# A change to a kernel

A Trainium2 kernel in raw Bass. Each change is traced through the code before it is run; then its result is given, and at the end why.

## The inputs

From the reference program:

~~~python
kernel_name = 'mk_seq_preln_d1_jaxref_r8_ccb9d7'
~~~

The reference program's inputs, by name, type and shape:

~~~text
L0_attn_x: float32 [4, 256, 256]
L0_attn_wq: float32 [2048, 256]
L0_attn_wk: float32 [512, 256]
L0_attn_wv: float32 [512, 256]
L0_attn_wo: float32 [256, 2048]
L0_ffn_W1: float32 [1024, 256]
L0_ffn_W2: float32 [256, 1024]
L0_ffn_W3: float32 [1024, 256]
~~~

## The kernel

This version passes the check below.

~~~python
from contextlib import ExitStack
import numpy as np
import concourse.bass as bass
from concourse import mybir
F32 = mybir.dt.float32
F32R = mybir.dt.float32r
ALU = mybir.AluOpType
ACT = mybir.ActivationFunctionType
P = 128
D = 256
KD = D // P
SEQ = 256
NSEQ = 4
HALVES = 2
TOK = NSEQ * SEQ // HALVES
BH = TOK // SEQ
TT = TOK // P
HEADS = 16
KVH = 4
PAIRS = HEADS // 2
PPG = PAIRS // KVH
HID = 1024
HT = HID // P
EPS = 1e-5
UNITS = HALVES * PAIRS
CH = 1024
AT_K, AT_V, AT_Q, AT_O = 0, CH, 2 * CH, 6 * CH
W_COLS = 10 * CH
AT_W2 = AT_K
AT_FF = AT_Q
CHUNKS = [("wk", 0, AT_K), ("wq", 0, AT_Q), ("wv", 0, AT_V), ("wq", 1, AT_Q + CH), ("wo", 0, AT_O),
          ("wq", 2, AT_Q + 2 * CH), ("wo", 1, AT_O + CH), ("wq", 3, AT_Q + 3 * CH), ("wo", 2, AT_O + 2 * CH),
          ("wo", 3, AT_O + 3 * CH),
          ("w1", 0, AT_FF), ("w3", 0, AT_FF + CH), ("w1", 1, AT_FF + 2 * CH), ("w3", 1, AT_FF + 3 * CH),
          ("w2", 0, AT_W2), ("w2", 1, AT_W2 + CH)]
CHUNK_NO = {(w, i): n for n, (w, i, _) in enumerate(CHUNKS)}
SLOTS = 3
FIRST_CHUNKS = 5
START = ([("X", 0, k) for k in range(KD)] + [("K", 0, 0), ("Q", 0, 0), ("V", 0, 0), ("Q", 0, 1), ("V", 0, 1),
          ("Q", 0, 2), ("V", 0, 2), ("Q", 0, 3), ("V", 0, 3)])
def queries(u):
    c, p = divmod(u + 2, PAIRS)
    return [("Q", c, 2 * p), ("Q", c, 2 * p + 1)] if u + 2 < UNITS else []
def key(u):
    c, p = divmod(u + 2, PAIRS)
    return [("K", c, p // PPG)] if u + 2 < UNITS and p % PPG == 0 else []
def values(u):
    return [("V", 1, t) for t in range(TT)] if u == PAIRS else []
def turned(u):
    c, p = divmod(u, PAIRS)
    return [("X", c + 1, k) for k in range(KD)] if p == PAIRS - 3 else []
def unit_chunk(u):
    if u < PAIRS:
        return FIRST_CHUNKS + u if FIRST_CHUNKS + u < CHUNK_NO[("w1", 0)] else None
    return {9: CHUNK_NO[("w1", 0)], 11: CHUNK_NO[("w3", 0)],
            12: CHUNK_NO[("w1", 1)], 13: CHUNK_NO[("w3", 1)]}.get(u)
def projected(u):
    return values(u)[:2] + key(u) + queries(u) + values(u)[2:] + turned(u)
LIN = START + [i for u in range(UNITS) for i in projected(u)]
LIN_NO = {item: n for n, item in enumerate(LIN)}
ROPE = [i for i in LIN if i[0] in "KQ"]
ROPE_NO = {item: n for n, item in enumerate(ROPE)}
V_NO = {item: n for n, item in enumerate(i for i in LIN if i[0] == "V")}
X_NO = {item: n for n, item in enumerate(i for i in LIN if i[0] == "X")}
S_FIRST0, S_SECOND, S_FIRST1 = range(3)
S_OF_SEQ = (S_FIRST0, S_FIRST1)
LIN_BANKS, S_BANKS = 3, 2
def p_slot(u, s):
    return S_SECOND + 2 * (u % 2) if s == S_SECOND else s
W2_TILES = 4
def build(nc, x, wk, wv, wq, wo, w1, w3, w2, cos, sin, decay, ident, hadamard, out):
    dram = {"wk": wk, "wv": wv, "wq": wq, "wo": wo, "w1": w1, "w3": w3, "w2": w2}
    with ExitStack() as ctx:
        def sb(name, shape, dt=F32):
            return ctx.enter_context(nc.sbuf_tensor(name, shape, dt))
        def sem(name):
            return ctx.enter_context(nc.semaphore(name))
        w_hi = sb("w_hi", [P, W_COLS], F32R)
        w_lo = sb("w_lo", [P, W_COLS], F32R)
        w_raw = sb("w_raw", [P, SLOTS, CH])
        x_sb = sb("x_sb", [P, HALVES * TT, D])
        xn = sb("xn", [P, TT, D])
        xt_hi = sb("xt_hi", [P, KD, TOK], F32R)
        xt_lo = sb("xt_lo", [P, KD, TOK], F32R)
        k_hi = sb("k_hi", [P, 2, TOK], F32R)
        k_lo = sb("k_lo", [P, 2, TOK], F32R)
        v_hid = sb("v_hid", [P, 2, TT * KVH * P], F32R)
        q_hid = sb("q_hid", [P, 2, 2 * 2 * TOK], F32R)
        rope_a = sb("rope_a", [P, 2, TOK])
        rope_b = sb("rope_b", [P, 2, TOK])
        qk = sb("qk", [P, 2, TOK])
        p_hi = sb("p_hi", [P, 4, TOK], F32R)
        p_lo = sb("p_lo", [P, 4, TOK], F32R)
        o_hi = sb("o_hi", [P, BH, 2, SEQ], F32R)
        o_lo = sb("o_lo", [P, BH, 2, SEQ], F32R)
        cos_sb = sb("cos_sb", [P, SEQ])
        sin_sb = sb("sin_sb", [P, SEQ])
        decay_sb = sb("decay_sb", [P, HEADS, SEQ])
        ident_sb = sb("ident_sb", [P, P])
        had_raw = sb("had_raw", [P, P])
        had = sb("had", [P, P], F32R)
        stats = sb("stats", [P, TT, 6])
        mean_var = sb("mean_var", [P, TT, 2])
        var_eps = sb("var_eps", [P, TT])
        rstd = sb("rstd", [P, TT])
        shift = sb("shift", [P, TT])
        minus_half = sb("minus_half", [P, TT])
        bank = [ctx.enter_context(nc.psum_tensor(f"bank{i}", [P, 512], F32)) for i in range(8)]
        s_bank = bank[LIN_BANKS:LIN_BANKS + S_BANKS]
        o_bank = bank[5]
        y_bank = bank[6:8]
        up_bank = (bank[0:2], bank[2:4])
        t_bank = bank[4:6]
        down_bank = (bank[6], bank[7], bank[4], bank[5])
        v_hi = v_hid[:, 0, :].rearrange("p (t g e) -> p t g e", t=TT, g=KVH)
        v_lo = v_hid[:, 1, :].rearrange("p (t g e) -> p t g e", t=TT, g=KVH)
        q_hi = q_hid[:, 0, :].rearrange("p (s h t) -> p s h t", s=2, h=2)
        q_lo = q_hid[:, 1, :].rearrange("p (s h t) -> p s h t", s=2, h=2)
        hid_hi = v_hid[:, :, :].rearrange("p a (h t) -> p (a h) t", t=TOK)
        hid_lo = q_hid[:, :, :].rearrange("p a (h t) -> p (a h) t", t=TOK)
        xn_flat = xn[:, :, :].rearrange("p t d -> p (t d)")
        x_loaded = [sem(f"x_loaded{i}") for i in range(NSEQ)]
        tables_loaded = sem("tables_loaded")
        decay_loaded = [sem(f"decay_loaded{i}") for i in range(4)]
        had_loaded = sem("had_loaded")
        w_loaded = [sem(f"w_loaded{s}") for s in range(SLOTS)]
        stored = sem("stored")
        w_hi_done, w_lo_done, had_done = sem("w_hi_done"), sem("w_lo_done"), sem("had_done")
        stats_done, mv_done, eps_done = sem("stats_done"), sem("mv_done"), sem("eps_done")
        half_set, rstd_done, xn_done = sem("half_set"), sem("rstd_done"), sem("xn_done")
        shift_done = sem("shift_done")
        lin_full, lin_free = sem("lin_full"), sem("lin_free")
        x_hi_done, v_hi_done = sem("x_hi_done"), sem("v_hi_done")
        swapped, rope_parts, rope_sum = sem("swapped"), sem("rope_parts"), sem("rope_sum")
        rope_hi, rope_lo = sem("rope_hi"), sem("rope_lo")
        s_full, mask_done, p_hi_done = sem("s_full"), sem("mask_done"), sem("p_hi_done")
        p_lo_done = sem("p_lo_done")
        o_full, o_hi_done, o_lo_done = sem("o_full"), sem("o_hi_done"), sem("o_lo_done")
        y_full, x2_done = sem("y_full"), sem("x2_done")
        up_full, silu_done, hid_done = sem("up_full"), sem("silu_done"), sem("hid_done")
        hid_hi_done, hid_lo_done = sem("hid_hi_done"), sem("hid_lo_done")
        fly_done, w2_hi_done, w2_lo_done = sem("fly_done"), sem("w2_hi_done"), sem("w2_lo_done")
        t_full, t_hi_done, t_free = sem("t_full"), sem("t_hi_done"), sem("t_free")
        down_full, out_done = sem("down_full"), sem("out_done")
        block = ctx.enter_context(nc.Block())
        def lin_bank(n):
            return bank[n] if n < len(bank) else bank[(n - len(bank)) % LIN_BANKS]
        def score_bank(u, s):
            return s_bank[(3 * u + s) % S_BANKS]
        def rope_dst(item):
            kind, _, n = item
            if kind == "K":
                return k_hi[:, n % 2, :], k_lo[:, n % 2, :]
            return q_hi[:, n // 2 % 2, n % 2, :], q_lo[:, n // 2 % 2, n % 2, :]
        def w2_part(w, m):
            return w[:, AT_W2 + m * 512:AT_W2 + (m + 1) * 512]
        def w2_tile(w, h):
            return w[:, AT_W2:AT_W2 + 2 * CH].rearrange("p (c a d) -> p c a d", c=2, a=HT)[:, :, h, :]
        @block.sync
        def _(sp):
            def load_chunk(n):
                if n >= SLOTS:
                    sp.wait_ge(w_lo_done, n - SLOTS + 1)
                w, i, _ = CHUNKS[n]
                sp.dma_start(w_raw[:, n % SLOTS, :], dram[w][i]).then_inc(w_loaded[n % SLOTS], 16)
            def load_x(c):
                for i in range(BH * c, BH * (c + 1)):
                    sp.dma_start(x_sb[:, 2 * i:2 * i + 2, :], x[i]).then_inc(x_loaded[i], 16)
            def load_decay(i):
                sp.dma_start(decay_sb[:, 4 * i:4 * i + 4, :], decay[i]).then_inc(decay_loaded[i], 16)
            load_x(0)
            for n in range(3):
                load_chunk(n)
            load_chunk(3)
            load_decay(0)
            load_chunk(4)
            load_decay(1)
            load_x(1)
            load_chunk(5)
            load_decay(2)
            load_decay(3)
            sp.dma_start(had_raw[:], hadamard).then_inc(had_loaded, 16)
            for n in range(6, len(CHUNKS)):
                load_chunk(n)
            for n in range(HALVES * TT):
                sp.wait_ge(out_done, n + 1)
                sp.dma_start(out[n], x_sb[:, n, :]).then_inc(stored, 16)
            sp.wait_ge(stored, 16 * HALVES * TT)
        @block.tensor
        def _(pe):
            def product(o, a_hi, a_lo, b_hi, b_lo, first, last, shared=False):
                pe.matmul(o, a_hi, b_hi, start=first, stop=False, skip_group_check=shared)
                pe.matmul(o, a_hi, b_lo, start=False, stop=False, skip_group_check=shared)
                return pe.matmul(o, a_lo, b_hi, start=False, stop=last, skip_group_check=shared)
            def lin_wait(item):
                n = LIN_NO[item]
                if n >= len(bank):
                    pe.wait_ge(lin_free, (n - LIN_BANKS if n >= len(bank) + LIN_BANKS else n - len(bank)) + 1)
                return lin_bank(n)
            def transpose_norm(dst, full, i, k):
                for t in range(TT):
                    pe.wait_ge(xn_done, TT * i + t + 1)
                    last = pe.transpose(dst[:, t * P:(t + 1) * P], xn[:, t, k * P:(k + 1) * P], ident_sb[:])
                last.then_inc(full, 1)
            def turn(i, k):
                transpose_norm(lin_wait(("X", i, k)), lin_full, i, k)
            def project(item):
                kind, c, h = item
                o = lin_wait(item)
                chunk = ("wk", 0) if kind == "K" else ("wq", h // 4)
                pe.wait_ge(w_lo_done, CHUNK_NO[chunk] + 1)
                at = (AT_K if kind == "K" else AT_Q) + h * KD * P
                for k in range(KD):
                    pe.wait_ge(lin_free, LIN_NO[("X", c, k)] + 1)
                    a = slice(at + k * P, at + (k + 1) * P)
                    last = product(o[:], w_hi[:, a], w_lo[:, a], xt_hi[:, k, :], xt_lo[:, k, :],
                                   k == 0, k == KD - 1)
                last.then_inc(lin_full, 1)
            def project_values(c, t):
                o = lin_wait(("V", c, t))
                pe.wait_ge(lin_free, LIN_NO[("X", c, KD - 1)] + 1)
                pe.wait_ge(w_lo_done, CHUNK_NO[("wv", 0)] + 1)
                for k in range(KD):
                    a, b = slice(t * P, (t + 1) * P), slice(AT_V + k * 512, AT_V + (k + 1) * 512)
                    last = product(o[:], xt_hi[:, k, a], xt_lo[:, k, a], w_hi[:, b], w_lo[:, b],
                                   k == 0, k == KD - 1)
                last.then_inc(lin_full, 1)
            def scores(u, s):
                c, p = divmod(u, PAIRS)
                ks, qs = p // PPG % 2, p % 2
                needed = max(ROPE_NO[("Q", c, 2 * p + 1)], ROPE_NO[("K", c, p // PPG)])
                pe.wait_ge(rope_lo, needed + 1)
                n, o = 3 * u + s, score_bank(u, s)
                if n >= S_BANKS:
                    pe.wait_ge(p_lo_done, n - S_BANKS + 1)
                if s == S_SECOND:
                    for b in range(BH):
                        a = slice(b * SEQ + P, (b + 1) * SEQ)
                        last = product(o[:, b * 256:(b + 1) * 256], k_hi[:, ks, a], k_lo[:, ks, a],
                                       q_hi[:, qs, :, a], q_lo[:, qs, :, a], True, True)
                else:
                    b = S_OF_SEQ.index(s)
                    a, i = slice(b * SEQ, b * SEQ + P), slice(b * SEQ, (b + 1) * SEQ)
                    last = product(o[:], k_hi[:, ks, a], k_lo[:, ks, a],
                                   q_hi[:, qs, :, i], q_lo[:, qs, :, i], True, True)
                last.then_inc(s_full, 1)
            def attend(u, b):
                c, p = divmod(u, PAIRS)
                g = p // PPG
                pe.wait_ge(p_lo_done, 3 * u + (S_FIRST1 if b else S_SECOND) + 1)
                pe.wait_ge(lin_free, LIN_NO[("V", c, 2 * b + 1)] + 1)
                if 2 * u + b:
                    pe.wait_ge(o_lo_done, 2 * u + b)
                s, second_slot = S_OF_SEQ[b], p_slot(u, S_SECOND)
                product(o_bank[:], v_hi[:, 2 * b, g, :], v_lo[:, 2 * b, g, :], p_hi[:, s, :], p_lo[:, s, :],
                        True, False)
                second = o_bank[:].rearrange("p (h t) -> p h t", h=2)[:, :, P:SEQ]
                a = slice(b * 256, (b + 1) * 256)
                product(second, v_hi[:, 2 * b + 1, g, :], v_lo[:, 2 * b + 1, g, :],
                        p_hi[:, second_slot, a], p_lo[:, second_slot, a], False, True).then_inc(o_full, 1)
            def project_out(u, b):
                c, p = divmod(u, PAIRS)
                pe.wait_ge(o_lo_done, 2 * u + b + 1)
                pe.wait_ge(w_lo_done, CHUNK_NO[("wo", p // 2)] + 1)
                if c and p == 0:
                    pe.wait_ge(x2_done, BH * (c - 1) + b + 1)
                for h in range(2):
                    w = slice(AT_O + (2 * p + h) * D, AT_O + (2 * p + h + 1) * D)
                    for t in range(2):
                        a = slice(t * P, (t + 1) * P)
                        last = product(y_bank[b][:, t * D:(t + 1) * D], o_hi[:, b, h, a], o_lo[:, b, h, a],
                                       w_hi[:, w], w_lo[:, w], p == 0 and h == 0 and t == 0,
                                       p == PAIRS - 1 and h == 1 and t == 1, shared=True)
                if p == PAIRS - 1:
                    last.then_inc(y_full, 1)
            def up(c, h):
                n = c * HT + h
                pe.wait_ge(w_lo_done, CHUNK_NO[("w3", h // 4)] + 1)
                if n == 0:
                    pe.wait_ge(lin_free, len(LIN))
                if n == 1:
                    pe.wait_ge(p_lo_done, 3 * UNITS - 1)
                if n >= 2:
                    pe.wait_ge(hid_done, n - 1)
                if c and h == 0:
                    pe.wait_ge(t_free, W2_TILES + KD)
                for j in range(2):
                    at = AT_FF + (h // 4 * 2 + j) * CH + h % 4 * KD * P
                    for k in range(KD):
                        a = slice(at + k * P, at + (k + 1) * P)
                        last = product(up_bank[n % 2][j][:], w_hi[:, a], w_lo[:, a], xt_hi[:, k, :], xt_lo[:, k, :],
                                       k == 0, k == KD - 1)
                last.then_inc(up_full, 1)
            def transform(m):
                pe.wait_ge(w2_lo_done, m // 2 + 1)
                if m == 0:
                    pe.wait_ge(had_done, 1)
                    pe.wait_ge(p_lo_done, 3 * UNITS)
                elif m == 1:
                    pe.wait_ge(o_lo_done, 2 * UNITS)
                else:
                    pe.wait_ge(t_free, m - 1)
                pe.matmul(t_bank[m % 2][:], had[:], w2_part(w_hi, m), start=True, stop=False)
                pe.matmul(t_bank[m % 2][:], had[:], w2_part(w_lo, m), start=False, stop=True).then_inc(t_full, 1)
            def down(c, h, tiles):
                pe.wait_ge(hid_lo_done, c * HT + h + 1)
                for t in tiles:
                    if h == 0 and c:
                        pe.wait_ge(out_done, t + 1)
                    elif h == 0 and t == 0:
                        pe.wait_ge(x2_done, HALVES * BH)
                        pe.wait_ge(t_free, W2_TILES)
                    elif h == 0 and t == 2:
                        pe.wait_ge(t_free, W2_TILES + KD)
                    a = slice(t * P, (t + 1) * P)
                    last = product(down_bank[t][:, 0:D], hid_hi[:, h, a], hid_lo[:, h, a],
                                   w2_tile(w_hi, h), w2_tile(w_lo, h), h == 0, h == HT - 1)
                    if h == HT - 1:
                        last.then_inc(down_full, 1)
            def fill(items):
                for item in items:
                    if item[0] == "X":
                        turn(*item[1:])
                    elif item[0] == "V":
                        project_values(*item[1:])
                    else:
                        project(item)
            pe.wait_ge(tables_loaded, 48)
            fill(START)
            for u in range(UNITS + 1):
                if u < UNITS:
                    scores(u, S_FIRST0)
                    scores(u, S_SECOND)
                if u == UNITS:
                    up(0, 2)
                if u > 1:
                    project_out(u - 2, 1)
                if u:
                    attend(u - 1, 1)
                if u < UNITS:
                    fill(values(u)[:2] + key(u) + queries(u)[:1])
                    scores(u, S_FIRST1)
                    fill(queries(u)[1:] + values(u)[2:])
                if u:
                    project_out(u - 1, 0)
                if u in (UNITS - 2, UNITS - 1):
                    up(0, u - UNITS + 2)
                if u < UNITS:
                    attend(u, 0)
                    fill(turned(u))
            up(0, 3)
            project_out(UNITS - 1, 1)
            for h in range(4, HT):
                up(0, h)
                if h in (4, 6):
                    transform(h - 4)
                    transform(h - 3)
            for k in range(KD):
                pe.wait_ge(t_free, W2_TILES - KD + k + 1)
                transpose_norm(t_bank[k], t_full, 3, k)
            for tiles in ((0, 1), (2, 3)):
                for h in range(HT):
                    down(0, h, tiles)
            for h in range(HT + 3):
                if h < HT:
                    up(1, h)
                if h >= 3:
                    down(1, h - 3, range(TT))
        @block.scalar
        def _(act):
            def high_weights(n):
                _, _, at = CHUNKS[n]
                act.wait_ge(w_loaded[n % SLOTS], 16 * (n // SLOTS + 1))
                if n >= CHUNK_NO[("w1", 0)]:
                    i = (at - AT_Q) // CH
                    act.wait_ge(lin_full, LIN_NO[("Q", 1, 4 * i + 3)] + 1)
                act.activation(w_hi[:, at:at + CH], w_raw[:, n % SLOTS, :], ACT.Copy).then_inc(w_hi_done, 1)
            def high_x(i, k):
                n = LIN_NO[("X", i, k)]
                act.wait_ge(lin_full, n + 1)
                act.activation(xt_hi[:, k, :], lin_bank(n)[:], ACT.Copy).then_inc(x_hi_done, 1)
            def norm_apply(i, tiles):
                half = i % HALVES
                act.wait_ge(shift_done, i)
                act.wait_ge(lin_full, LIN_NO[("X", i - 1, KD - 1)] + 1)
                for t in tiles:
                    act.activation(xn[:, t, :], x_sb[:, half * TT + t, :], ACT.Identity, bias=shift[:, t:t + 1],
                                   scale=rstd[:, t:t + 1]).then_inc(xn_done, 1)
            def high_v(c, t):
                n = LIN_NO[("V", c, t)]
                act.wait_ge(lin_full, n + 1)
                act.activation(v_hi[:, t, :, :].rearrange("p g e -> p (g e)"), lin_bank(n)[:],
                               ACT.Copy).then_inc(v_hi_done, 1)
            def swap(item):
                n, r = LIN_NO[item], ROPE_NO[item]
                act.wait_ge(lin_full, n + 1)
                if r >= 2:
                    act.wait_ge(rope_sum, r - 1)
                h = P // 2
                act.activation(rope_b[0:h, r % 2, :], lin_bank(n)[h:P], ACT.Copy)
                act.activation(rope_b[h:P, r % 2, :], lin_bank(n)[0:h], ACT.Copy).then_inc(swapped, 1)
            def high_rope(item):
                r = ROPE_NO[item]
                act.wait_ge(rope_sum, r + 1)
                act.activation(rope_dst(item)[0], qk[:, r % 2, :], ACT.Copy).then_inc(rope_hi, 1)
            def high_p(u, s):
                n = 3 * u + s
                act.wait_ge(mask_done, n + 1)
                act.activation(p_hi[:, p_slot(u, s), :], score_bank(u, s)[:], ACT.Copy).then_inc(p_hi_done, 1)
            def high_o(u, b):
                act.wait_ge(o_full, 2 * u + b + 1)
                act.activation(o_hi[:, b, :, :].rearrange("p h t -> p (h t)"), o_bank[:],
                               ACT.Copy).then_inc(o_hi_done, 1)
            def silu(n):
                act.wait_ge(up_full, n + 1)
                if n >= 2:
                    act.wait_ge(hid_done, n - 1)
                act.activation(rope_a[:, n % 2, :], up_bank[n % 2][0][:], ACT.Silu).then_inc(silu_done, 1)
            def high_hid(n):
                act.wait_ge(hid_done, n + 1)
                if n < 4:
                    act.wait_ge(o_full, 2 * UNITS - 1 + n // 2)
                act.activation(hid_hi[:, n % HT, :], rope_b[:, n % 2, :], ACT.Copy).then_inc(hid_hi_done, 1)
            def high_w2(dc):
                _, _, at = CHUNKS[CHUNK_NO[("w2", dc)]]
                act.wait_ge(fly_done, 3 * (dc + 1))
                act.activation(w_hi[:, at:at + CH], xn_flat, ACT.Copy).then_inc(w2_hi_done, 1)
            def high_t(m):
                act.wait_ge(t_full, m + 1)
                dst = w2_part(w_hi, m) if m < W2_TILES else xt_hi[:, m - W2_TILES, :]
                act.activation(dst, t_bank[m % 2][:], ACT.Copy).then_inc(t_hi_done, 1)
            def fill(*lists):
                for items in lists:
                    for item in items:
                        if item[0] == "X":
                            high_x(*item[1:])
                        elif item[0] == "V":
                            high_v(*item[1:])
                        else:
                            swap(item)
            act.dma_start(ident_sb[:], ident).then_inc(tables_loaded, 16)
            act.dma_start(cos_sb[:], cos).then_inc(tables_loaded, 16)
            act.dma_start(sin_sb[:], sin).then_inc(tables_loaded, 16)
            high_weights(0)
            high_x(0, 0)
            high_x(0, 1)
            high_weights(1)
            high_weights(2)
            high_weights(3)
            swap(("K", 0, 0))
            swap(("Q", 0, 0))
            high_v(0, 0)
            high_rope(("K", 0, 0))
            swap(("Q", 0, 1))
            high_v(0, 1)
            high_rope(("Q", 0, 0))
            swap(("Q", 0, 2))
            high_v(0, 2)
            high_rope(("Q", 0, 1))
            swap(("Q", 0, 3))
            high_v(0, 3)
            high_rope(("Q", 0, 2))
            high_p(0, S_FIRST0)
            high_rope(("Q", 0, 3))
            high_p(0, S_SECOND)
            high_weights(4)
            for u in range(UNITS):
                k, q, v = key(u), queries(u), values(u)
                late = queries(u - 1)[1:] if u else []
                if u:
                    fill(turned(u - 1))
                    high_p(u, S_FIRST0)
                    for item in late:
                        high_rope(item)
                    high_p(u, S_SECOND)
                    high_o(u - 1, 1)
                fill(v[:2] + k + q[:1])
                high_p(u, S_FIRST1)
                for item in k:
                    high_rope(item)
                fill(q[1:])
                for item in q[:1]:
                    high_rope(item)
                fill(v[2:])
                if u in (UNITS - 2, UNITS - 1):
                    silu(u - UNITS + 2)
                high_o(u, 0)
                if unit_chunk(u) is not None:
                    high_weights(unit_chunk(u))
                if u % PAIRS == 4:
                    norm_apply(u // PAIRS + 1, range(TT))
            high_hid(0)
            high_hid(1)
            high_w2(0)
            silu(2)
            high_o(UNITS - 1, 1)
            high_hid(2)
            act.wait_ge(had_loaded, 16)
            act.activation(had[:], had_raw[:], ACT.Copy).then_inc(had_done, 1)
            silu(3)
            high_hid(3)
            high_w2(1)
            for n in range(4, HALVES * HT):
                silu(n)
                if n == 6:
                    high_t(2)
                    high_t(3)
                high_hid(n)
                if n == 4:
                    high_t(0)
                    high_t(1)
                if n == 7:
                    high_t(4)
                    high_t(5)
        @block.gpsimd
        def _(pool):
            def inverse_deviation(i):
                pool.wait_ge(eps_done, i + 1)
                pool.tensor_tensor(rstd[:], var_eps[:], minus_half[:], ALU.pow).then_inc(rstd_done, 1)
            def rope_add(item):
                r = ROPE_NO[item]
                pool.wait_ge(rope_parts, r + 1)
                if r >= 2:
                    pool.wait_ge(rope_lo, r - 1)
                pool.tensor_tensor(qk[:, r % 2, :], rope_a[:, r % 2, :], rope_b[:, r % 2, :],
                                   ALU.add).then_inc(rope_sum, 1)
            def low_rope(item):
                r = ROPE_NO[item]
                hi, lo = rope_dst(item)
                pool.wait_ge(rope_hi, r + 1)
                pool.tensor_tensor(lo, qk[:, r % 2, :], hi.bitcast(F32), ALU.subtract).then_inc(rope_lo, 1)
            def low_weights(n):
                _, _, at = CHUNKS[n]
                pool.wait_ge(w_hi_done, n + 1)
                pool.tensor_tensor(w_lo[:, at:at + CH], w_raw[:, n % SLOTS, :], w_hi[:, at:at + CH].bitcast(F32),
                                   ALU.subtract).then_inc(w_lo_done, 1)
            def butterfly(dc, step):
                n = CHUNK_NO[("w2", dc)]
                if step:
                    pool.wait_ge(fly_done, 3 * dc + step)
                else:
                    pool.wait_ge(w_loaded[n % SLOTS], 16 * (n // SLOTS + 1))
                    if dc:
                        pool.wait_ge(w2_lo_done, dc)
                    else:
                        pool.wait_ge(lin_full, LIN_NO[("X", 2, KD - 1)] + 1)
                src, dst = w_raw[:, n % SLOTS, :], xn_flat
                if step == 1:
                    src, dst = dst, src
                s, d = (a.rearrange("p (m two r) -> p m two r", m=1 << step, two=2) for a in (src, dst))
                pool.tensor_tensor(d[:, :, 0, :], s[:, :, 0, :], s[:, :, 1, :], ALU.add)
                pool.tensor_tensor(d[:, :, 1, :], s[:, :, 0, :], s[:, :, 1, :], ALU.subtract).then_inc(fly_done, 1)
            pool.memset(minus_half[:], -0.5).then_inc(half_set, 1)
            pool.wait_ge(half_set, 1)
            inverse_deviation(0)
            rope_add(("K", 0, 0))
            rope_add(("Q", 0, 0))
            low_rope(("K", 0, 0))
            rope_add(("Q", 0, 1))
            low_rope(("Q", 0, 0))
            low_rope(("Q", 0, 1))
            rope_add(("Q", 0, 2))
            rope_add(("Q", 0, 3))
            low_rope(("Q", 0, 2))
            low_rope(("Q", 0, 3))
            low_weights(4)
            for u in range(UNITS):
                k, q = key(u), queries(u)
                late = queries(u - 1)[1:] if u else []
                for item in late:
                    low_rope(item)
                if u % PAIRS == 3:
                    inverse_deviation(u // PAIRS + 1)
                for item in k + q[:1]:
                    rope_add(item)
                for item in k + q[:1]:
                    low_rope(item)
                for item in q[1:]:
                    rope_add(item)
                if unit_chunk(u) is not None:
                    low_weights(unit_chunk(u))
                if u >= UNITS - 2:
                    for step in range(3):
                        butterfly(u - UNITS + 2, step)
            inverse_deviation(3)
        @block.vector
        def _(dve):
            def tile_stats(i, t):
                half = i % HALVES
                if i >= HALVES:
                    dve.wait_ge(x2_done, BH * half + t // 2 + 1)
                else:
                    dve.wait_ge(x_loaded[BH * half + t // 2], 16)
                if i:
                    dve.wait_ge(mv_done, TT * i)
                dve.bn_stats(stats[:, t, :], x_sb[:, half * TT + t, :]).then_inc(stats_done, 1)
            def norm_variance(i):
                for t in range(TT):
                    dve.wait_ge(stats_done, TT * i + t + 1)
                    dve.bn_aggr(mean_var[:, t, :], stats[:, t, :]).then_inc(mv_done, 1)
                dve.wait_ge(mv_done, TT * (i + 1))
                dve.tensor_scalar(var_eps[:], mean_var[:, :, 1], EPS, None, ALU.add).then_inc(eps_done, 1)
            def norm_shift(i):
                dve.wait_ge(rstd_done, i + 1)
                if i == 2:
                    dve.wait_ge(xn_done, TT * i)
                dve.scalar_tensor_tensor(shift[:], mean_var[:, :, 0], -1.0, rstd[:], ALU.mult,
                                         ALU.mult).then_inc(shift_done, 1)
            def norm_apply(i, tiles):
                half = i % HALVES
                dve.wait_ge(rstd_done, i + 1)
                if i:
                    dve.wait_ge(lin_full, LIN_NO[("X", i - 1, KD - 1)] + 1)
                if i == 3:
                    dve.wait_ge(w2_lo_done, 2)
                for t in tiles:
                    dve.tensor_scalar(xn[:, t, :], x_sb[:, half * TT + t, :], mean_var[:, t, 0:1], rstd[:, t:t + 1],
                                      ALU.subtract, ALU.mult).then_inc(xn_done, 1)
            def low_weights(n):
                _, _, at = CHUNKS[n]
                dve.wait_ge(w_hi_done, n + 1)
                dve.tensor_tensor(w_lo[:, at:at + CH], w_raw[:, n % SLOTS, :], w_hi[:, at:at + CH].bitcast(F32),
                                  ALU.subtract).then_inc(w_lo_done, 1)
            def low_x(i, k):
                n = LIN_NO[("X", i, k)]
                dve.wait_ge(x_hi_done, X_NO[("X", i, k)] + 1)
                dve.tensor_tensor(xt_lo[:, k, :], lin_bank(n)[:], xt_hi[:, k, :].bitcast(F32),
                                  ALU.subtract).then_inc(lin_free, 1)
            def low_v(c, t):
                n = LIN_NO[("V", c, t)]
                dve.wait_ge(v_hi_done, V_NO[("V", c, t)] + 1)
                dve.tensor_tensor(v_lo[:, t, :, :].rearrange("p g e -> p (g e)"), lin_bank(n)[:],
                                  v_hi[:, t, :, :].rearrange("p g e -> p (g e)").bitcast(F32),
                                  ALU.subtract).then_inc(lin_free, 1)
            def rotate(item):
                n, r = LIN_NO[item], ROPE_NO[item]
                dve.wait_ge(swapped, r + 1)
                if r >= 2:
                    dve.wait_ge(rope_sum, r - 1)
                src, a, b = (m.rearrange("p (b t) -> p b t", b=BH)
                             for m in (lin_bank(n)[:], rope_a[:, r % 2, :], rope_b[:, r % 2, :]))
                c, s = (tb[:].unsqueeze(1).broadcast_to([P, BH, SEQ]) for tb in (cos_sb, sin_sb))
                dve.tensor_tensor(a, src, c, ALU.mult).then_inc(lin_free, 1)
                dve.tensor_tensor(b, b, s, ALU.mult).then_inc(rope_parts, 1)
            def mask(u, s):
                c, p = divmod(u, PAIRS)
                n = 3 * u + s
                dve.wait_ge(s_full, n + 1)
                if c == 0 and p % 2 == 0:
                    dve.wait_ge(decay_loaded[p // 2], 16)
                table = decay_sb[:, 2 * p:2 * p + 2, :]
                src = score_bank(u, s)[:].rearrange("p (h t) -> p h t", h=2)
                if s == S_SECOND:
                    table = table[:, :, 0:P].unsqueeze(1).broadcast_to([P, BH, 2, P])
                    src = score_bank(u, s)[:].rearrange("p (b h t) -> p b h t", b=BH, h=2)
                dve.tensor_tensor(src, src, table, ALU.mult).then_inc(mask_done, 1)
            def low_p(u, s):
                n = 3 * u + s
                dve.wait_ge(p_hi_done, n + 1)
                at = p_slot(u, s)
                dve.tensor_tensor(p_lo[:, at, :], score_bank(u, s)[:], p_hi[:, at, :].bitcast(F32),
                                  ALU.subtract).then_inc(p_lo_done, 1)
            def low_o(u, b):
                dve.wait_ge(o_hi_done, 2 * u + b + 1)
                dve.tensor_tensor(o_lo[:, b, :, :].rearrange("p h t -> p (h t)"), o_bank[:],
                                  o_hi[:, b, :, :].rearrange("p h t -> p (h t)").bitcast(F32),
                                  ALU.subtract).then_inc(o_lo_done, 1)
            def add_attention(c, b):
                dve.wait_ge(y_full, BH * c + b + 1)
                tiles = x_sb[:, c * TT + 2 * b:c * TT + 2 * b + 2, :]
                dve.tensor_tensor(tiles, y_bank[b][:].rearrange("p (t d) -> p t d", t=2), tiles,
                                  ALU.add).then_inc(x2_done, 1)
            def hidden(n):
                dve.wait_ge(silu_done, n + 1)
                if n >= 2:
                    dve.wait_ge(hid_lo_done, n - 1)
                dve.tensor_tensor(rope_b[:, n % 2, :], up_bank[n % 2][1][:], rope_a[:, n % 2, :],
                                  ALU.mult).then_inc(hid_done, 1)
            def low_hid(n):
                dve.wait_ge(hid_hi_done, n + 1)
                dve.tensor_tensor(hid_lo[:, n % HT, :], rope_b[:, n % 2, :], hid_hi[:, n % HT, :].bitcast(F32),
                                  ALU.subtract).then_inc(hid_lo_done, 1)
            def low_w2(dc):
                _, _, at = CHUNKS[CHUNK_NO[("w2", dc)]]
                dve.wait_ge(w2_hi_done, dc + 1)
                dve.tensor_tensor(w_lo[:, at:at + CH], xn_flat, w_hi[:, at:at + CH].bitcast(F32),
                                  ALU.subtract).then_inc(w2_lo_done, 1)
            def low_t(m):
                dve.wait_ge(t_hi_done, m + 1)
                if m < W2_TILES:
                    dst, hi = w2_part(w_lo, m), w2_part(w_hi, m)
                else:
                    dst, hi = xt_lo[:, m - W2_TILES, :], xt_hi[:, m - W2_TILES, :]
                dve.tensor_tensor(dst, t_bank[m % 2][:], hi.bitcast(F32), ALU.subtract).then_inc(t_free, 1)
            def finish(n):
                dve.wait_ge(down_full, n + 1)
                dve.tensor_tensor(x_sb[:, n, :], down_bank[n % TT][:, 0:D], x_sb[:, n, :],
                                  ALU.add).then_inc(out_done, 1)
            def fill(*lists):
                for items in lists:
                    for item in items:
                        if item[0] == "X":
                            low_x(*item[1:])
                        elif item[0] == "V":
                            low_v(*item[1:])
                        else:
                            rotate(item)
            for t in range(TT):
                tile_stats(0, t)
            norm_variance(0)
            norm_apply(0, range(TT))
            low_weights(0)
            low_x(0, 0)
            low_x(0, 1)
            low_weights(1)
            low_weights(2)
            dve.wait_ge(tables_loaded, 48)
            fill(START[2:5])
            low_weights(3)
            fill(START[5:])
            mask(0, S_FIRST0)
            mask(0, S_SECOND)
            low_p(0, S_FIRST0)
            low_p(0, S_SECOND)
            for u in range(UNITS):
                k, q, v = key(u), queries(u), values(u)
                if u:
                    mask(u, S_FIRST0)
                    fill(turned(u - 1))
                    mask(u, S_SECOND)
                    low_p(u, S_FIRST0)
                    low_p(u, S_SECOND)
                    low_o(u - 1, 1)
                fill(v[:2] + k)
                if u == PAIRS + 1:
                    add_attention(0, 1)
                mask(u, S_FIRST1)
                fill(q[:1])
                low_p(u, S_FIRST1)
                fill(q[1:] + v[2:])
                if u in (UNITS - 2, UNITS - 1):
                    hidden(u - UNITS + 2)
                low_o(u, 0)
                if u == PAIRS:
                    add_attention(0, 0)
                i, p = u // PAIRS + 1, u % PAIRS
                for t in ((0,), (1, 2), (3,))[p] if p < 3 else ():
                    tile_stats(i, t)
                if p == 2:
                    norm_variance(i)
                if p == 3:
                    norm_shift(i)
            low_hid(0)
            low_hid(1)
            low_w2(0)
            hidden(2)
            low_o(UNITS - 1, 1)
            add_attention(1, 0)
            low_hid(2)
            hidden(3)
            low_hid(3)
            add_attention(1, 1)
            for t in range(TT):
                tile_stats(3, t)
            norm_variance(3)
            hidden(4)
            low_w2(1)
            low_hid(4)
            low_t(0)
            low_t(1)
            hidden(5)
            low_hid(5)
            norm_apply(3, range(TT))
            hidden(6)
            low_t(2)
            low_t(3)
            low_hid(6)
            hidden(7)
            low_hid(7)
            low_t(4)
            low_t(5)
            for n in range(TT):
                finish(n)
            for n in range(HT, 2 * HT):
                hidden(n)
                low_hid(n)
            for n in range(TT, 2 * TT):
                finish(n)
def tables():
    f = np.float32
    inv_freq = f(1.0) / f(10000.0) ** (np.arange(0, P, 2, dtype=f) / f(P))
    angle = (np.arange(SEQ, dtype=f)[None, :] * inv_freq[:, None]).astype(f).astype(np.float64)
    cos = np.concatenate([np.cos(angle)] * 2).astype(f)
    sin = np.concatenate([-np.sin(angle), np.sin(angle)]).astype(f)
    lam = np.exp2(f(-8.0) * np.arange(1, HEADS + 1, dtype=f) / f(HEADS)).astype(np.float64)
    lag = np.arange(SEQ)[None, :] - np.arange(P)[:, None]
    decay = np.where(lag[:, None, :] >= 0, np.exp(-lam[None, :, None] * np.maximum(lag, 0)[:, None, :]), 0.0)
    decay = decay.astype(f).reshape(P, 4, 4, SEQ).transpose(1, 0, 2, 3)
    signs = np.array([[-1.0 if bin(i & j).count("1") % 2 else 1.0 for j in range(P)] for i in range(P)])
    return {"cos": cos, "sin": sin, "decay": decay, "ident": np.eye(P, dtype=f),
            "hadamard": (signs / np.sqrt(HID)).astype(f)}
def layouts(x, wq, wk, wv, wo, w1, w2, w3):
    def stationary(w):
        r = w.reshape(-1, 4, P, KD, P).transpose(0, 4, 1, 3, 2)
        return r.reshape(-1, P, 4 * KD * P)
    return {
        "x": x.reshape(NSEQ, 2, P, D).transpose(0, 2, 1, 3),
        "wk": stationary(wk),
        "wv": wv.reshape(1, KVH * P, KD, P).transpose(0, 3, 2, 1).reshape(1, P, CH),
        "wq": stationary(wq),
        "wo": wo.reshape(D, 4, 4, P).transpose(1, 3, 2, 0).reshape(4, P, CH),
        "w1": stationary(w1),
        "w3": stationary(w3),
        "w2": w2.reshape(2, P, HT, P).transpose(0, 3, 2, 1).reshape(2, P, CH),
    }
def kernel(L0_attn_x, L0_attn_wq, L0_attn_wk, L0_attn_wv, L0_attn_wo, L0_ffn_W1, L0_ffn_W2, L0_ffn_W3):
    import concourse.bacc as bacc
    from concourse.bass_utils import run_bass_kernel_spmd
    laid = layouts(*(np.asarray(a) for a in (L0_attn_x, L0_attn_wq, L0_attn_wk, L0_attn_wv, L0_attn_wo,
                                              L0_ffn_W1, L0_ffn_W2, L0_ffn_W3)))
    laid.update(tables())
    nc = bacc.Bacc("TRN2", target_bir_lowering=False, num_devices=1)
    arrays, args = {}, {}
    for name, a in laid.items():
        a = np.ascontiguousarray(a)
        arrays[f"in_{name}"] = a
        args[name] = nc.dram_tensor(f"in_{name}", a.shape, mybir.dt.from_np(a.dtype), kind="ExternalInput").ap()
    out = nc.dram_tensor("out", (HALVES * TT, P, D), F32, kind="ExternalOutput").ap()
    build(nc, out=out, **args)
    r = run_bass_kernel_spmd(nc, [arrays], core_ids=[0])
    return r.results[0]["out"].reshape(NSEQ, SEQ, D)
~~~

## The check

Each version is built for the chip and then run in the instruction-level simulator with its race detector on. The run must end, and the outputs must be finite and agree with the reference within bounds. A version can fail by a data race, a semaphore race, a deadlock, NaN or inf, wrong values, a read of memory that it has not written, or a refusal by the build. The simulator fills memory that was never written with NaN and refuses most reads of bytes that still belong to an earlier tile.

## Change 1, to the kernel above

~~~diff
--- before.py
+++ after.py
@@ -36,6 +36,7 @@
 CHUNK_NO = {(w, i): n for n, (w, i, _) in enumerate(CHUNKS)}
 SLOTS = 3
 FIRST_CHUNKS = 5
+LOW_ON_DVE = 4
 START = ([("X", 0, k) for k in range(KD)] + [("K", 0, 0), ("Q", 0, 0), ("V", 0, 0), ("Q", 0, 1), ("V", 0, 1),
           ("Q", 0, 2), ("V", 0, 2), ("Q", 0, 3), ("V", 0, 3)])
 def queries(u):
@@ -125,7 +126,8 @@
         had_loaded = sem("had_loaded")
         w_loaded = [sem(f"w_loaded{s}") for s in range(SLOTS)]
         stored = sem("stored")
-        w_hi_done, w_lo_done, had_done = sem("w_hi_done"), sem("w_lo_done"), sem("had_done")
+        w_hi_done, had_done = sem("w_hi_done"), sem("had_done")
+        w_lo_dve, w_lo_pool = sem("w_lo_dve"), sem("w_lo_pool")
         stats_done, mv_done, eps_done = sem("stats_done"), sem("mv_done"), sem("eps_done")
         half_set, rstd_done, xn_done = sem("half_set"), sem("rstd_done"), sem("xn_done")
         shift_done = sem("shift_done")
@@ -143,6 +145,11 @@
         t_full, t_hi_done, t_free = sem("t_full"), sem("t_hi_done"), sem("t_free")
         down_full, out_done = sem("down_full"), sem("out_done")
         block = ctx.enter_context(nc.Block())
+        def wait_low_weights(engine, n):
+            if n < LOW_ON_DVE:
+                engine.wait_ge(w_lo_dve, n + 1)
+            else:
+                engine.wait_ge(w_lo_pool, n + 1 - LOW_ON_DVE)
         def lin_bank(n):
             return bank[n] if n < len(bank) else bank[(n - len(bank)) % LIN_BANKS]
         def score_bank(u, s):
@@ -160,7 +167,7 @@
         def _(sp):
             def load_chunk(n):
                 if n >= SLOTS:
-                    sp.wait_ge(w_lo_done, n - SLOTS + 1)
+                    wait_low_weights(sp, n - SLOTS)
                 w, i, _ = CHUNKS[n]
                 sp.dma_start(w_raw[:, n % SLOTS, :], dram[w][i]).then_inc(w_loaded[n % SLOTS], 16)
             def load_x(c):
@@ -208,7 +215,7 @@
                 kind, c, h = item
                 o = lin_wait(item)
                 chunk = ("wk", 0) if kind == "K" else ("wq", h // 4)
-                pe.wait_ge(w_lo_done, CHUNK_NO[chunk] + 1)
+                wait_low_weights(pe, CHUNK_NO[chunk])
                 at = (AT_K if kind == "K" else AT_Q) + h * KD * P
                 for k in range(KD):
                     pe.wait_ge(lin_free, LIN_NO[("X", c, k)] + 1)
@@ -219,7 +226,7 @@
             def project_values(c, t):
                 o = lin_wait(("V", c, t))
                 pe.wait_ge(lin_free, LIN_NO[("X", c, KD - 1)] + 1)
-                pe.wait_ge(w_lo_done, CHUNK_NO[("wv", 0)] + 1)
+                wait_low_weights(pe, CHUNK_NO[("wv", 0)])
                 for k in range(KD):
                     a, b = slice(t * P, (t + 1) * P), slice(AT_V + k * 512, AT_V + (k + 1) * 512)
                     last = product(o[:], xt_hi[:, k, a], xt_lo[:, k, a], w_hi[:, b], w_lo[:, b],
@@ -261,7 +268,7 @@
             def project_out(u, b):
                 c, p = divmod(u, PAIRS)
                 pe.wait_ge(o_lo_done, 2 * u + b + 1)
-                pe.wait_ge(w_lo_done, CHUNK_NO[("wo", p // 2)] + 1)
+                wait_low_weights(pe, CHUNK_NO[("wo", p // 2)])
                 if c and p == 0:
                     pe.wait_ge(x2_done, BH * (c - 1) + b + 1)
                 for h in range(2):
@@ -275,7 +282,7 @@
                     last.then_inc(y_full, 1)
             def up(c, h):
                 n = c * HT + h
-                pe.wait_ge(w_lo_done, CHUNK_NO[("w3", h // 4)] + 1)
+                wait_low_weights(pe, CHUNK_NO[("w3", h // 4)])
                 if n == 0:
                     pe.wait_ge(lin_free, len(LIN))
                 if n == 1:
@@ -446,34 +453,40 @@
             high_x(0, 1)
             high_weights(1)
             high_weights(2)
-            high_weights(3)
             swap(("K", 0, 0))
             swap(("Q", 0, 0))
+            high_rope(("K", 0, 0))
             high_v(0, 0)
-            high_rope(("K", 0, 0))
             swap(("Q", 0, 1))
+            high_rope(("Q", 0, 0))
             high_v(0, 1)
-            high_rope(("Q", 0, 0))
             swap(("Q", 0, 2))
             high_v(0, 2)
             high_rope(("Q", 0, 1))
             swap(("Q", 0, 3))
             high_v(0, 3)
+            high_weights(3)
+            high_weights(4)
+            high_p(0, S_FIRST0)
             high_rope(("Q", 0, 2))
-            high_p(0, S_FIRST0)
+            high_p(0, S_SECOND)
+            swap(("K", 0, 1))
+            high_p(0, S_FIRST1)
             high_rope(("Q", 0, 3))
-            high_p(0, S_SECOND)
-            high_weights(4)
-            for u in range(UNITS):
+            swap(("Q", 0, 4))
+            high_o(0, 0)
+            high_rope(("K", 0, 1))
+            swap(("Q", 0, 5))
+            high_rope(("Q", 0, 4))
+            high_weights(5)
+            for u in range(1, UNITS):
                 k, q, v = key(u), queries(u), values(u)
-                late = queries(u - 1)[1:] if u else []
-                if u:
-                    fill(turned(u - 1))
-                    high_p(u, S_FIRST0)
-                    for item in late:
-                        high_rope(item)
-                    high_p(u, S_SECOND)
-                    high_o(u - 1, 1)
+                fill(turned(u - 1))
+                high_p(u, S_FIRST0)
+                for item in queries(u - 1)[1:]:
+                    high_rope(item)
+                high_p(u, S_SECOND)
+                high_o(u - 1, 1)
                 fill(v[:2] + k + q[:1])
                 high_p(u, S_FIRST1)
                 for item in k:
@@ -533,7 +546,7 @@
                 _, _, at = CHUNKS[n]
                 pool.wait_ge(w_hi_done, n + 1)
                 pool.tensor_tensor(w_lo[:, at:at + CH], w_raw[:, n % SLOTS, :], w_hi[:, at:at + CH].bitcast(F32),
-                                   ALU.subtract).then_inc(w_lo_done, 1)
+                                   ALU.subtract).then_inc(w_lo_pool, 1)
             def butterfly(dc, step):
                 n = CHUNK_NO[("w2", dc)]
                 if step:
@@ -560,14 +573,19 @@
             low_rope(("Q", 0, 0))
             low_rope(("Q", 0, 1))
             rope_add(("Q", 0, 2))
+            low_weights(4)
             rope_add(("Q", 0, 3))
             low_rope(("Q", 0, 2))
             low_rope(("Q", 0, 3))
-            low_weights(4)
-            for u in range(UNITS):
+            rope_add(("K", 0, 1))
+            rope_add(("Q", 0, 4))
+            low_rope(("K", 0, 1))
+            low_rope(("Q", 0, 4))
+            rope_add(("Q", 0, 5))
+            low_weights(5)
+            for u in range(1, UNITS):
                 k, q = key(u), queries(u)
-                late = queries(u - 1)[1:] if u else []
-                for item in late:
+                for item in queries(u - 1)[1:]:
                     low_rope(item)
                 if u % PAIRS == 3:
                     inverse_deviation(u // PAIRS + 1)
@@ -620,7 +638,7 @@
                 _, _, at = CHUNKS[n]
                 dve.wait_ge(w_hi_done, n + 1)
                 dve.tensor_tensor(w_lo[:, at:at + CH], w_raw[:, n % SLOTS, :], w_hi[:, at:at + CH].bitcast(F32),
-                                  ALU.subtract).then_inc(w_lo_done, 1)
+                                  ALU.subtract).then_inc(w_lo_dve, 1)
             def low_x(i, k):
                 n = LIN_NO[("X", i, k)]
                 dve.wait_ge(x_hi_done, X_NO[("X", i, k)] + 1)
@@ -715,22 +733,26 @@
             low_weights(1)
             low_weights(2)
             dve.wait_ge(tables_loaded, 48)
-            fill(START[2:5])
+            fill(START[2:10])
+            mask(0, S_FIRST0)
             low_weights(3)
-            fill(START[5:])
-            mask(0, S_FIRST0)
+            low_p(0, S_FIRST0)
             mask(0, S_SECOND)
-            low_p(0, S_FIRST0)
+            mask(0, S_FIRST1)
+            fill(START[10:] + key(0))
             low_p(0, S_SECOND)
-            for u in range(UNITS):
+            fill(queries(0)[:1])
+            low_o(0, 0)
+            low_p(0, S_FIRST1)
+            tile_stats(1, 0)
+            for u in range(1, UNITS):
                 k, q, v = key(u), queries(u), values(u)
-                if u:
-                    mask(u, S_FIRST0)
-                    fill(turned(u - 1))
-                    mask(u, S_SECOND)
-                    low_p(u, S_FIRST0)
-                    low_p(u, S_SECOND)
-                    low_o(u - 1, 1)
+                mask(u, S_FIRST0)
+                fill(queries(0)[1:] if u == 1 else turned(u - 1))
+                mask(u, S_SECOND)
+                low_p(u, S_FIRST0)
+                low_p(u, S_SECOND)
+                low_o(u - 1, 1)
                 fill(v[:2] + k)
                 if u == PAIRS + 1:
                     add_attention(0, 1)
~~~

### Trace

1. The hunks in order.
 - A constant `LOW_ON_DVE = 4` is added.
 - Semaphore `w_lo_done` becomes `w_lo_dve` and `w_lo_pool`.
 - Helper `wait_low_weights` picks one of them by chunk number.
 - Its callers are `load_chunk` (slots of `w_raw`), `project`, `project_values`, `project_out` and `up`.
 - ACT: the prologue is reordered, unit 0 is unrolled, and the loop starts at 1 (`rope_b`, `qk`, q/k/p/o high parts, banks 0-5).
 - Pool: `w_lo_pool` is incremented, `low_weights(4)` moves earlier, and unit 0 is unrolled.
 - DVE: `w_lo_dve` is incremented, START is split at 10, unit 0 is unrolled, and Q(0,5) moves into trip u=1.

2. Do the split counts match the chunks? DVE runs `low_weights` on 0, 1, 2, 3. Pool runs 4, 5, then `unit_chunk(u)`: u=1..4 give 6..9, and u=9, 11, 12, 13 give 10..13. Chunk n is therefore increment n+1 of `w_lo_dve` for n<4 and increment n-3 of `w_lo_pool` otherwise, which is exactly `n + 1 - LOW_ON_DVE`. Each semaphore has one incrementing engine. No printed line still uses `w_lo_done`; `transform` and `norm_apply` wait on `w2_lo_done`.

3. `w_raw` slots. Chunk 3 (slot 0) waits for dve>=1, chunk 4 for dve>=2, chunk 5 for dve>=3, chunk 6 for dve>=4, chunk 7 (slot 1) for pool>=1, chunk 14 for chunk 11 (pool>=8), and chunk 15 for chunk 12 (pool>=9). Each is the last reader of that slot, and that reader itself waited on `w_hi_done`, so the ACT read is covered too.

4. Did the old shared count carry an order that is now lost? `project_out` for wo0 waits only for pool>=1, and it reads only chunk 4. `up(0,0)` waits for chunk 11 (pool>=8), and chunk 10 is pool increment 7. Q weights 0..3 wait for chunk 1, Q(0,4) for chunk 3 (dve>=4), Q(0,8) for chunk 5 (pool>=2). K and V wait for dve>=1 and dve>=3. Overwriting `w_hi` at AT_Q+CH by chunk 11 still waits for `lin_full` of Q(1,7), whose PE stream had waited for dve>=4. Nothing is lost.

5. Numbers of the linear items: X 0,1; K00 2; Q00 3; V00 4; Q01 5; V01 6; Q02 7; V02 8; Q03 9; V03 10; K01 11; Q04 12; Q05 13; Q06 14. Rope numbers: K00 0, Q00..Q03 1..4, K01 5, Q04 6, Q05 7. DVE now handles 0, 1, then `START[2:10]` = 2..9, then `START[10:] + key(0)` = 10, 11, then 12, and in trip u=1 item 13. `lin_free` stays in number order. `turned(0)` is empty, so replacing it at u=1 loses nothing. ACT swaps K00, Q00, Q01, Q02, Q03, K01, Q04, Q05 in rope order; `high_rope` and the Pool's `rope_add` and `low_rope` also follow it, and `high_v` goes 0..3.

6. Start-up deadlock? ACT `high_rope(K00)` now precedes `high_v(0,0)`. It needs `rope_sum`>=1, so DVE's rotate of K00, which needs swapped>=1 and low weights 1 and 2; `high_weights(1)` and `(2)` are already issued. `high_rope(Q00)` needs the rotate of Q00 only. `high_rope(Q01)` needs rope_sum 3; DVE reaches Q01 after V00, whose `v_hi_done` is 1. Pool's `rope_add(Q01)` needs rope_lo>=1, given by `low_rope(K00)`. PE's V02, Q03, V03 need lin_free 1, 2, 3. All are met.

7. The stretch around `low_weights(3)`. DVE first runs `mask(0, S_FIRST0)`, needing s_full 1. PE needs rope_lo>=3: Pool `low_rope(Q01)` after ACT `high_rope(Q01)`, which precedes `swap(Q03)`. Then `low_weights(3)` needs w_hi_done 4; ACT issues chunks 3 and 4 before `high_p`, and their loads wait only for dve>=1 and dve>=2. `low_p` FIRST0 follows `high_p` with mask_done 1. Pool's earlier `low_weights(4)` needs w_hi_done 5, already on its way before any ACT wait on a mask. Closed.

8. DVE now waits in `mask(0, S_FIRST1)` before V03, K01 and Q04. PE reaches those scores after K01 (lin_free>=9, DVE has 10), Q04 (lin_free>=10, dve>=4) and p_lo_done>=1. All precede the mask on DVE, so the suspected circle does not exist. Next, K01's rotate needs swapped 6: ACT's `swap(("K", 0, 1))` comes before `high_p(0, S_FIRST1)` and needs rope_sum>=4, given by Pool's `rope_add(Q02)`.

9. `low_o(0, 0)` stands before `low_p(0, S_FIRST1)`. It needs o_full 1. PE's `attend(0,0)` needs p_lo_done>=2 and is preceded by Q05, with lin_free>=11. DVE has done V03 and `low_p` SECOND. On ACT, `high_o` follows `high_rope(Q03)` (rope_sum 5) and `swap(Q04)` (rope_sum>=5, lin_full 13), all available. The rotate of Q04 before it needs swapped 7, from that same swap. Then p_hi_done 3 is ready.

10. First looped trip. PE scores n=3 need p_lo_done 2 and rope_lo 5; n=4 needs p_lo_done 3, incremented before DVE enters u=1. DVE masks n=3, then rotates Q05 with swapped 8. ACT's `swap(Q05)` needs rope_sum 6, from Pool `rope_add(K01)` with rope_lo>=4, supplied by low Q02. `high_rope(Q04)` needs rope_sum 7: Pool's add needs rope_lo>=5, from low Q03. `high_weights(5)` needs a load gated by dve>=3. `high_p(1, S_FIRST0)` then has mask_done 4. `high_rope(Q05)` needs rope_sum 8, from the add gated by rope_lo>=6, supplied by low K01. Later trips keep their body: a middle trip u=8 still issues `values`, `key` and `queries` as before, and u=15 still reaches `silu` and `hidden`.

11. Overwrites in the scratch buffers. Swap r waits for rope_sum r-1, so add r-2 has read `rope_b`; add r waits for rope_lo r-1, so `qk` is free. `high_rope(Q04)` rewrites `q_hi[:, 0, 0, :]`, read by all three scores of unit 0; ACT has passed `high_p(0, S_FIRST1)`, hence s_full 3. K01 uses k slot 1, unused so far. `high_p(1, S_FIRST0)` rewrites p slot 0 after `high_o(0,0)` saw o_full 1; slot 2 is rewritten after `high_o(0,1)`; SECOND of u=1 uses slot 3.

12. PSUM. Bank 3 (Q00) and bank 4 (V00) become score banks: rope_lo>=3 implies the rotate of Q01, which follows both readers in VectorE's queue, strict FIFO according to the Trainium skill's page on PSUM. Bank 5 held Q01, also covered. Score n=2 rewrites bank 3 after p_lo_done 1. Bank 0 passes from V02 to K01 at lin_free 9, and from K01 to Q06 at lin_free 12. mask, high and low of one bank are chained by `mask_done` and `p_hi_done`. No two engines meet in a bank.

13. `tile_stats(1, 0)` after the prologue waits for x_loaded[2] and mv_done 4; trips 1 and 2 add tiles 1, 2 and 3, and `stats_done` keeps its order. Nothing from unit 0 is dropped: `norm_variance`, `norm_apply` and `inverse_deviation` start at p=2, 4 and 3.

14. No fault was found. The riskiest new access is DVE's early wait in `mask(0, S_FIRST1)`, ahead of V03 and K01; it is closed by `low_p(0, S_FIRST0)` and `low_weights(3)` standing before it. The ACT write of Q(0,4)'s high part is closed by `high_p(0, S_FIRST1)`. The forecast is that the version passes.

Verdict before the run: it passes the check (chance of passing: 93 in 100).

### Result

The version passed the check. It also gave the right result on a Trainium2 chip.

## Why change 1 passed

A near version failed with a data race:

~~~text
RaceCondition: Single-core race (core 0)
READ(w_raw) without proper synchronization with prior op WRITE(w_raw) that updates w_loaded1 to 32, but this READ only waited on w_loaded1 >= 16. The prior op is SDMA packets on HWDGE queue of SP (qSPDynamicHW) engines 0,1,2,3,4,5,6,7,8,9,10,11,12,13,14,15 (#7 on engine 0).
Prior Instruction I-61 :  SP DMACopy wait:S[w_lo_done]>=2 out=[dt.float32@w_raw_set+1024:[[3072, 128], [1, 1024]]] in=[dt.float32@in_wo_set:[[1024, 128], [1, 1024]]] queue=qSPDynamicHW mode=Copy oob_is_err=True cce_op=AluOpType.bypass single_packet=False ant_dge_precooked=True  update:S[w_loaded1]+=16
[cut]
~~~

From that version to this one (the hunks that bear on the fault; 8 others are left out):

~~~diff
--- before.py
+++ after.py
@@ -447,5 +454,4 @@
             high_weights(1)
             high_weights(2)
-            high_weights(3)
             swap(("K", 0, 0))
             swap(("Q", 0, 0))
@@ -541,5 +547,5 @@
                 pool.wait_ge(w_hi_done, n + 1)
                 pool.tensor_tensor(w_lo[:, at:at + CH], w_raw[:, n % SLOTS, :], w_hi[:, at:at + CH].bitcast(F32),
-                                   ALU.subtract).then_inc(w_lo_done, 1)
+                                   ALU.subtract).then_inc(w_lo_pool, 1)
             def butterfly(dc, step):
                 n = CHUNK_NO[("w2", dc)]
@@ -633,5 +639,5 @@
                 dve.wait_ge(w_hi_done, n + 1)
                 dve.tensor_tensor(w_lo[:, at:at + CH], w_raw[:, n % SLOTS, :], w_hi[:, at:at + CH].bitcast(F32),
-                                  ALU.subtract).then_inc(w_lo_done, 1)
+                                  ALU.subtract).then_inc(w_lo_dve, 1)
             def low_x(i, k):
                 n = LIN_NO[("X", i, k)]
~~~

The easiest place to break is the prologue count that pairs ACT's `high_weights` with the later subtraction. Pool's `low_weights(4)` waits for `w_hi_done` 5. In this version ACT runs chunks 0, 1, 2, then 3 and 4, once each, so increment 5 is chunk 4's. ACT had waited for `w_loaded1` at 32, and Pool inherits that order.

The near version kept the early `high_weights(3)` beside the later one. Increment 5 was then the second run of chunk 3, ahead of chunk 4's. The message shows the chunk 4 load (`in_wo`, raising `w_loaded1` to 32) against a `w_raw` read ordered only behind 16, chunk 1's load. The reader is cut off; likely it is Pool's `low_weights(4)`. Removing the early call prevents this.

A second place is the order of low parts. Pool's `low_weights(4)` now follows `rope_add(("Q", 0, 2))`, which does not imply DVE's `low_weights(3)`. One shared count could be met by either engine, so increments on `w_lo_dve` and `w_lo_pool` keep it exact. No run of a shared count with the duplicate removed is shown here. In the old kernel Pool reached chunk 4 after `low_rope(("Q", 0, 3))`, whose rotate followed DVE's `low_weights(3)`.

The deciding rule, from the code and message: a count proves only the increments that must lie below it.

The trace in hindsight. The forecast was right. Step 2 decided most of it: increment n+1 of `w_lo_dve` or n-3 of `w_lo_pool`, one incrementing engine each; steps 6 to 10 closed the start-up waits. Step 7 names `w_hi_done` 4 and 5 and places chunks 3 and 4 before `high_p`, but no step counts the `high_weights` calls to show each chunk runs once, which is where the near version failed. Step 4 finds nothing lost without saying that Pool's chunk 4 may now overtake DVE's chunk 3. The pass settles the deadlock doubts of steps 6, 8 and 9 for this program. No step rested on left-out lines.

To carry over. When weight-preparation calls are moved between places in a prologue, count each producer call on its engine so that increment n+1 still belongs to chunk n. When two engines raise one such count, check that the move leaves their increments ordered, or that each has its own semaphore.
